# A change to a kernel

A Trainium2 kernel in raw Bass. Each change is traced through the code before it is run; then its result is given, and at the end why.

## The inputs

The reference program's inputs, by name, type and shape:

~~~text
L0_attn_x: float32 [16, 256, 256]
L0_attn_Wk: float32 [256, 256]
L0_attn_Wv: float32 [256, 256]
L0_attn_Wr: float32 [256, 256]
L0_attn_Wo: float32 [256, 256]
L0_attn_tm_k: float32 [1, 1, 256]
L0_attn_tm_v: float32 [1, 1, 256]
L0_attn_tm_r: float32 [1, 1, 256]
L0_attn_time_decay: float32 [256]
L0_attn_time_first: float32 [256]
L0_attn_ln_g: float32 [256]
L0_attn_ln_b: float32 [256]
L0_ffn_weight: float32 [256, 256]
L0_ffn_bias: float32 [256]
L1_attn_Wqa: float32 [256, 192]
L1_attn_q_ln_w: float32 [192]
L1_attn_Wqb: float32 [192, 3072]
L1_attn_Wkva: float32 [256, 128]
L1_attn_kv_ln_w: float32 [64]
L1_attn_Wkvb: float32 [64, 4096]
L1_attn_Wo: float32 [2048, 256]
L1_ffn_wq_gate: int32 [704, 256]
L1_ffn_s_gate: float32 [704]
L1_ffn_wq_up: int32 [704, 256]
L1_ffn_s_up: float32 [704]
L1_ffn_wq_down: int32 [256, 704]
L1_ffn_s_down: float32 [256]
L2_attn_W: float32 [256, 256]
L2_attn_g1: float32 [16]
L2_attn_g2: float32 [16]
L2_attn_g3: float32 [16]
L2_ffn_weight: float32 [256, 256]
L2_ffn_scale: float32 [256]
L2_ffn_expert_masks: float32 [32, 256, 256]
L2_ffn_router_w: float32 [32, 256]
L3_attn_w_qkv: float32 [768, 256]
L3_attn_b_qkv: float32 [768]
L3_attn_w_dense: float32 [256, 256]
L3_attn_b_dense: float32 [256]
L3_ffn_gate_w: float32 [16, 256]
L3_ffn_w_gate: float32 [16, 256, 176]
L3_ffn_w_up: float32 [16, 256, 176]
L3_ffn_w_down: float32 [16, 176, 256]
L3_ffn_sw_gate: float32 [256, 352]
L3_ffn_sw_up: float32 [256, 352]
L3_ffn_sw_down: float32 [352, 256]
~~~

## The kernel

This version passes the check below. Parts that the changes do not touch are left out, as marked.

~~~python
import numpy as np
import concourse.bass as bass
from concourse import mybir
from contextlib import ExitStack, contextmanager
F32 = mybir.dt.float32
BF16 = mybir.dt.bfloat16
I32 = mybir.dt.int32
U32 = mybir.dt.uint32
ALU = mybir.AluOpType
ACT = mybir.ActivationFunctionType
AX = mybir.AxisListType
P = 128
D = 256
DH = D // P
B, T = 16, 256
N = B * T
NT = N // P
# ... lines 18 to 21 left out
        self.eng, self.sem, self.per, self.base, self.n = eng, sem, per, 0, 0
    def start(self, t, at=0):
        self.base, self.n = t * self.per + at, 0
# ... lines 25 to 42 left out
class Core:
    def __init__(self, nc, dram, stack):
        self.nc, self.dram = nc, dram
        self.X = stack.enter_context(nc.sbuf_tensor("X", [P, NT, D], F32))
        self.ident = stack.enter_context(nc.sbuf_tensor("ident", [P, P], F32))
        self.identb = stack.enter_context(nc.sbuf_tensor("identb", [P, P], BF16))
        self.half = stack.enter_context(nc.sbuf_tensor("minus_half", [P, 64], F32))
        self.stats = stack.enter_context(nc.sbuf_tensor("bn_stats", [P, NT, 6], F32))
        self.mean = stack.enter_context(nc.sbuf_tensor("mean", [P, NT], F32))
        self.rstd = stack.enter_context(nc.sbuf_tensor("rstd", [P, NT], F32))
# ... lines 53 to 59 left out
        self.PS = stack.enter_context(nc.psum_tensor("banks", [P, 8, 512], F32))
    @contextmanager
    def stage(self, name):
        nc, sems = self.nc, []
        with ExitStack() as stack:
            def sb(tag, shape, dt=F32):
                return stack.enter_context(nc.sbuf_tensor(f"{name}_{tag}", shape, dt))
# ... lines 67 to 93 left out
        stats_done, own, var_ready, rstd_done = sem("stats"), sem("own"), sem("var"), sem("rstd")
# ... lines 95 to 118 left out
    nc, X, PS = core.nc, core.X, core.PS
# ... lines 120 to 127 left out
    nc, X, PS = core.nc, core.X, core.PS
    START = -1e38
    with core.stage("rw") as (sb, sem):
        W = sb("W", [P, 3, DH, D])
# ... lines 132 to 135 left out
        first = sb("first", [P, DH])
        negdecay = sb("negdecay", [P, DH, T])
        xn = sb("xn", [P, 2, TPB, D])
# ... lines 139 to 141 left out
        ex = sb("ex", [P, 2, 4, DH, T])
# ... lines 143 to 148 left out
        loaded, zeroed, edges, clamped = sem("loaded"), sem("zeroed"), sem("edges"), sem("clamped")
        exp_ready, weights_ready, xn_ready, xn_free = sem("expd"), sem("weights"), sem("xn_ready"), sem("xn_free")
        xt_ps, xt_ready, kvr_ready, r_free, kv_free = sem("xt_ps"), sem("xt_ready"), sem("kvr"), sem("r_free"), sem("kv_free")
        pp_ready, q_ready, args_dve, args_pool = sem("pp_ready"), sem("q_ready"), sem("args_d"), sem("args_p")
        exps_ready, scans_ready, e2v_ready, nd_ready = sem("exps"), sem("scans"), sem("e2v_ready"), sem("nd_ready")
# ... lines 154 to 337 left out
    nc, X, PS = core.nc, core.X, core.PS
# ... lines 339 to 346 left out
        loaded, w_ready, n_ready, ng_ready, rn_ready = (sem(x) for x in ("loaded", "w_ready", "n_ready", "ng_ready", "rn_ready"))
        rt_ps, rt_ready, y_ps, added, own = (sem(x) for x in ("rt_ps", "rt_ready", "y_ps", "added", "own"))
# ... lines 349 to 368 left out
                def add(t, u):
                    dve.wait_ge(y_ps, t + 1)
                    dve.tensor_tensor(out=X[:, bass.ds(t, 1), :], in0=X[:, bass.ds(t, 1), :], in1=PS[:, 2 + u, 0:D],
                                      op=ALU.add).then_inc(added, 1)
# ... lines 373 to 404 left out
                def front(t, u):
                    pe.wait_ge(rn_ready, t + 1)
                    for h in range(DH):
                        last = pe.transpose(PS[:, u, h * P:h * P + P], rn[:, u, h * P:h * P + P], core.ident[:, :])
                    last.then_inc(rt_ps, 1)
# ... lines 410 to 416 left out
def ahead(eng, n, first, body):
    first(0, 0)
    with eng.Fori(0, n // 2 - 1) as i:
        body(2 * i, 0, True)
        body(2 * i + 1, 1, True)
    body(n - 2, 0, True)
    body(n - 1, 1, False)
# ... lines 424 to 432 left out
    nc, X, PS = core.nc, core.X, core.PS
# ... lines 434 to 436 left out
        W = sb("W", [P, DH, D])
# ... lines 438 to 440 left out
        bias = sb("bias", [P, D])
        xn = sb("xn", [P, 2, D])
        xT = sb("xT", [P, 2, DH, P])
        loaded, ones_ready, part_ready, total_ps, w_ready = (sem(x) for x in ("loaded", "ones", "part", "total", "w_ready"))
        own, xn_ready, biased, xt_ps, xt_ready, y_ps, added = (
            sem(x) for x in ("own", "xn_ready", "biased", "xt_ps", "xt_ready", "y_ps", "added"))
# ... lines 447 to 484 left out
                def add(t, u):
                    dve.wait_ge(y_ps, t + 1)
                    dve.wait_ge(biased, t + 1)
                    dve.tensor_tensor(out=X[:, bass.ds(t, 1), :], in0=X[:, bass.ds(t, 1), :], in1=PS[:, 2 + u, 0:D],
                                      op=ALU.add).then_inc(added, 1)
# ... lines 490 to 510 left out
                def front(t, u):
                    pe.wait_ge(xn_ready, t + 1)
                    for h in range(DH):
                        last = pe.transpose(PS[:, u, h * P:h * P + P], xn[:, u, h * P:h * P + P], core.ident[:, :])
                    last.then_inc(xt_ps, 1)
# ... lines 516 to 524 left out
GT = 4
def blocks(hid):
    return [min(P, hid - at) for at in range(0, hid, P)]
def gated_ffn(core, tag, hid, prepare, router=None):
    nc, X, PS = core.nc, core.X, core.PS
# ... lines 530 to 536 left out
        xn = sb("xn", [P, 2, GT, D])
        xT = sb("xT", [P, 2, DH, GT * P])
# ... lines 539 to 542 left out
        xn_ready, xt_ps, xt_ready, gu_ps, silu_ready, h_ready, y_ps, added, lg_ps, lg_ready, n_stored, n_free = (
            sem(x) for x in ("xn_ready", "xt_ps", "xt_ready", "gu_ps", "silu", "h_ready", "y_ps", "added", "lg_ps",
                             "lg_ready", "n_stored", "n_free"))
# ... lines 546 to 656 left out
        load_g, load_u, load_d, own, gate_made = (sem(x) for x in ("load_g", "load_u", "load_d", "own", "gate_made"))
# ... lines 658 to 684 left out
HEADS = 16
NOPE, ROPE, VDIM = 128, 64, 128
QL, KL = 192, 64
# ... lines 688 to 690 left out
def latent_attention(core):
    with ExitStack() as keep:
        def sb(tag, shape, dt=F32):
            return keep.enter_context(core.nc.sbuf_tensor("la_" + tag, shape, dt))
# ... lines 695 to 701 left out
    nc, PS = core.nc, core.PS
# ... lines 703 to 711 left out
        loaded, loaded_o, own, prod_ps, prod_free, prod2_ps, rope_done = (
            sem(x) for x in ("loaded", "loaded_o", "own", "prod_ps", "prod_free", "prod2", "rope"))
# ... lines 714 to 761 left out
def latent_heads(core, q1, q2, out):
    nc, X, PS = core.nc, core.X, core.PS
# ... lines 764 to 769 left out
    with core.stage("lh") as (sb, sem):
# ... lines 771 to 774 left out
        mask = sb("mask", [P, P], BF16)
        xn = sb("xn", [P, TPB, D])
        xT = sb("xT", [P, DH, T])
# ... lines 778 to 787 left out
        KT = sb("KT", [P, 2, T])
# ... lines 789 to 791 left out
        QT = sb("QT", [P, 2, HEADS, T])
        negm = sb("negm", [P, 4])
# ... lines 794 to 797 left out
        rz = sb("rz", [P, 4])
# ... lines 799 to 803 left out
        S = {n: sem(n) for n in names}
        with nc.Block() as block:
# ... lines 806 to 815 left out
                def tokens(b):
                    pe.wait_ge(S["xn_ready"], b + 1)
                    for h in range(DH):
                        for k in range(TPB):
                            last = pe.transpose(PS[:, 5, h * T + k * P:h * T + k * P + P], xn[:, k, h * P:h * P + P],
                                                core.ident[:, :])
                    last.then_inc(S["xt_ps"], 1)
# ... lines 823 to 881 left out
                def output(b, g):
                    for k in range(TPB):
                        last = pe.matmul(PS[:, 7, k * D:k * D + D], oT[:, g % 2, k * P:k * P + P], out[:, g, :],
                                         start=(g == 0 and k == 0), stop=(g == PAIRS - 1 and k == TPB - 1),
                                         skip_group_check=True)
                    if g == PAIRS - 1:
                        last.then_inc(S["y_ps"], 1)
# ... lines 889 to 950 left out
                def finish(b, u):
                    pe.wait_ge(S["ot_ready"], PAIRS * b + PAIRS - 1)
                    turn_latents(b, PAIRS - 1)
                    output(b, PAIRS - 2)
                    pe.wait_ge(S["ot_ready"], PAIRS * b + PAIRS)
                    output(b, PAIRS - 1)
                overlapped(pe, B, first, body, finish)
            @block.scalar
            def _(act):
                link = Chain(act, S["own2"], 2 * TPB)
                def tokens(b):
                    act.wait_ge(S["xt_ps"], b + 1)
                    act.activation(xT[:, :, :], PS[:, 5, :].rearrange("p (h t) -> p h t", h=DH),
                                   ACT.Copy).then_inc(S["xt_ready"], 1)
# ... lines 965 to 979 left out
                def turned(b, u):
                    act.wait_ge(S["qct_ps"], b + 1)
                    act.activation(qc1[:, :], PS[:, 6, 0:T], ACT.Copy)
                    act.activation(qc2[:, :], PS[0:R2, 6, T:2 * T], ACT.Copy).then_inc(S["qct_ready"], 1)
                    act.wait_ge(S["kt_ps"], b + 1)
                    act.activation(KT[:, u, :], PS[:, 5, 0:T], ACT.Copy).then_inc(S["kt_ready"], 1)
# ... lines 986 to 990 left out
                def turn(b, u, i):
                    if i % 2 == 0:
                        k, j = i // 4, i % 4
                        act.wait_ge(S["qt_ps"], 8 * b + i + 1)
                        act.activation(QT[:, u, 4 * j:4 * j + 4, k * P:k * P + P],
                                       PS[:, 5, :].rearrange("p (h t) -> p h t", h=4), ACT.Copy).then_inc(S["qt_a"], 1)
                def exps(b, g):
# ... lines 998 to 1004 left out
                def first(b, u):
# ... lines 1006 to 1014 left out
                def body(b, u, prev, more):
# ... lines 1016 to 1075 left out
            def _(dve):
# ... lines 1077 to 1093 left out
                def turn(b, u, i):
                    if i % 2:
                        k, j = i // 4, i % 4
                        dve.wait_ge(S["qt_ps"], 8 * b + i + 1)
                        dve.tensor_copy(QT[:, u, 4 * j:4 * j + 4, k * P:k * P + P],
                                        PS[:, 6, :].rearrange("p (h t) -> p h t", h=4)).then_inc(S["qt_d"], 1)
                def maxima(b, g):
                    dve.wait_ge(S["s_ps"], PAIRS * b + g + 1)
                    dve.tensor_reduce(out=negm[:, 0:2], in_=PS[:, 0, :].rearrange("p (i t) -> p i t", i=2),
                                      axis=AX.X, op=ALU.max, negate=True)
                    link.start(b, g)
                    link(dve.tensor_reduce(out=negm[:, 2:4], in_=PS[:, 1, 0:T].rearrange("p (i t) -> p i t", i=2),
                                           axis=AX.X, op=ALU.max, negate=True))
                    dve.sem_inc(S["negm_ready"], 1)
                def finish_latents(b, g):
                    dve.wait_ge(S["o_ps"], PAIRS * b + g + 1)
                    o = PS[:, 4, 0:4 * W1].rearrange("p (q i c) -> p q i c", q=2, i=2)
                    dve.reciprocal(out=rz[:, :], in_=o[:, :, :, KL]).then_inc(S["rz_ready"], 1)
# ... lines 1112 to 1118 left out
                def add(b):
                    dve.wait_ge(S["y_ps"], b + 1)
                    t = TPB * b
                    dve.tensor_tensor(out=X[:, bass.ds(t, TPB), :], in0=X[:, bass.ds(t, TPB), :],
                                      in1=PS[:, 7, :].rearrange("p (k d) -> p k d", k=TPB), op=ALU.add).then_inc(S["added"], 1)
                def first(b, u):
                    normalise(b)
                    latents(b, u)
                    for i in range(8):
                        turn(b, u, i)
                    maxima(b, 0)
                def body(b, u, prev, more):
                    for g in range(PAIRS):
                        if g == 0 and more:
                            normalise(b + 1)
                        dve.wait_ge(S["pt_ps"], PAIRS * b + g + 1)
                        dve.tensor_copy(t1[:, g % 2, :, :],
                                        PS[:, 3, 0:T].rearrange("p (i t) -> p i t", i=2)).then_inc(S["pt_d"], 1)
                        if g + 1 < PAIRS:
                            maxima(b, g + 1)
                        elif more:
                            maxima(b + 1, 0)
                        if g == 1 and more:
                            latents(b + 1, 1 - u)
                        if more:
                            for i in TURNS.get(g, ((), ()))[0]:
                                turn(b + 1, 1 - u, i)
                        finish_latents(b, g)
                        if g >= 1:
                            turned_latents(b, g - 1)
                        elif prev:
                            turned_latents(b - 1, PAIRS - 1)
                        if g == 1 and prev:
                            add(b - 1)
                        if more:
                            for i in TURNS.get(g, ((), ()))[1]:
                                turn(b + 1, 1 - u, i)
                def finish(b, u):
                    turned_latents(b, PAIRS - 1)
# ... lines 1158 to 1164 stand in the diff
    at = h * P + P - HD - HD * (h % HPH)
    return padded[:, at:at + P]
def head_masks(pool, link, hmask):
    link(pool.memset(hmask[:, :], 1.0))
    link(pool.affine_select(out=hmask[:, :], in_=hmask[:, :], compare_op=ALU.is_ge, fill=0.0, base=0,
                            pattern=[[-HD, HPH]], channel_multiplier=1))
    link(pool.affine_select(out=hmask[:, :], in_=hmask[:, :], compare_op=ALU.is_ge, fill=0.0, base=HD - 1,
                            pattern=[[HD, HPH]], channel_multiplier=-1))
def mask_keys(pool, KTm, KT, hmask, half, n):
    return pool.tensor_tensor(out=KTm[:, half * HPH:half * HPH + HPH, :],
                              in0=KT[:, half:half + 1, :].broadcast_to([P, HPH, n]),
                              in1=hmask[:, :].rearrange("p (h t) -> p h t", t=1).broadcast_to([P, HPH, n]), op=ALU.mult)
def double_attention(core):
    nc, X, PS = core.nc, core.X, core.PS
    PAIRS = HEADS // 2
    statistics(core, "4", X, LN_EPS)
    with core.stage("da") as (sb, sem):
        WT = sb("WT", [P, DH, D])
        W = sb("W", [P, DH, D])
        g = sb("g", [P, 3, HEADS, HD])
        zero = sb("zero", [P, 2048])
        hmask = sb("hmask", [P, HPH])
        xn = sb("xn", [P, TPB, D])
        xT = sb("xT", [P, DH, T])
        w = sb("w", [P, TPB * HEADS, HD])
        sq = sb("sq", [P, TPB * HEADS, HD])
# ... lines 1191 to 1194 left out
        QT = sb("QT", [P, 2, DH, T])
        KT = sb("KT", [P, DH, T])
        KTm = sb("KTm", [P, 2, HEADS, T])
        negm = sb("negm", [P, 2, 2, TPB])
        z = sb("z", [P, 2, 2, TPB])
        rz = sb("rz", [P, 2, 2, TPB])
        ex = sb("ex", [P, 2, 2, TPB, T])
        diag = sb("diag", [P, 2, 2, TPB, P])
        G = sb("G", [P, 2, 2, TPB, T])
        yT = sb("yT", [P, DH, T])
        S = {n: sem(n) for n in (
            "loaded padded zeroed stored hmade xn_ready xt_ps xt_ready w_ps w_ready sq_ready ms_ready rs_ready n_ready "
            "qk_ready v_ready qt_ps qt_ready kt_ps kt_ready km_ready s_ps negm_ready exp_done diag_ready pt_ps g_ready "
            "y_ps y_ready out_ps added own ownr").split()}
        with nc.Block() as block:
            @block.sync
            def _(sp):
                sp.dma_start(WT[:, :, :], core.dram["W2T"].rearrange("(h p) e -> p h e", p=P)).then_inc(S["loaded"], 16)
                sp.dma_start(W[:, :, :], core.dram["W2"].rearrange("(h p) e -> p h e", p=P)).then_inc(S["loaded"], 16)
# ... lines 1214 to 1220 left out
            def _(pe):
                pe.wait_ge(S["loaded"], 3 * 16)
                def tokens(b):
                    pe.wait_ge(S["xn_ready"], b + 1)
                    for h in range(DH):
                        for k in range(TPB):
                            last = pe.transpose(PS[:, 7, h * T + k * P:h * T + k * P + P], xn[:, k, h * P:h * P + P],
                                                core.ident[:, :])
                    last.then_inc(S["xt_ps"], 1)
                def project(b):
# ... lines 1231 to 1236 left out
                def turn(b, a, ready):
                    for h in range(DH):
                        for k in range(TPB):
                            last = pe.transpose(PS[:, 7, h * T + k * P:h * T + k * P + P], q[:, a, k, h * P:h * P + P],
                                                core.ident[:, :])
                    last.then_inc(ready, 1)
                def output(b):
# ... lines 1244 to 1249 left out
                def scores(b, u, c):
# ... lines 1251 to 1258 left out
                def first(b, u):
# ... lines 1260 to 1268 left out
                def body(b, u, prev, more):
# ... lines 1270 to 1315 left out
                def finish(b, u):
                    pe.wait_ge(S["added"], b)
                    output(b)
                overlapped(pe, B, first, body, finish)
            @block.scalar
            def _(act):
                act.sem_inc(S["y_ready"], 1)
# ... lines 1323 to 1325 left out
                def heads_of(half, b):
                    act.wait_ge(S["y_ps"], 2 * b + half + 1)
                    act.activation(yT[:, half, :], PS[:, 6, 0:T], ACT.Copy).then_inc(S["y_ready"], 1)
                def exps(b, c):
# ... lines 1330 to 1332 left out
                    for i in range(2):
                        for k in range(TPB):
                            last = act.activation(ex[:, w_, i, k, :], PS[:, 2 * w_ + i, k * T:k * T + T], ACT.Exp,
                                                  bias=negm[:, w_, i, k:k + 1], accum_out=z[:, w_, i, k:k + 1])
                    last.then_inc(S["exp_done"], 1)
                def first(b, u):
# ... lines 1339 to 1343 left out
                    for i in range(2):
                        for k in range(TPB):
                            last = act.activation(ex[:, 0, i, k, :], PS[:, i, k * T:k * T + T], ACT.Exp,
                                                  bias=negm[:, 0, i, k:k + 1], accum_out=z[:, 0, i, k:k + 1])
# ... lines 1348 to 1367 left out
                def finish(b, u):
                    heads_of(1, b)
# ... lines 1370 to 1424 left out
                def maxima(b, c):
                    w_ = c % 2
                    dve.wait_ge(S["s_ps"], PAIRS * b + c + 1)
                    dve.tensor_reduce(out=negm[:, w_, :, :].rearrange("p i k -> p (i k)"),
                                      in_=PS[:, 2 * w_:2 * w_ + 2, :].rearrange("p i (k t) -> p (i k) t", k=TPB),
                                      axis=AX.X, op=ALU.max, negate=True).then_inc(S["negm_ready"], 1)
# ... lines 1431 to 1449 left out
                def add(b):
                    dve.wait_ge(S["out_ps"], b + 1)
                    t = TPB * b
                    dve.tensor_tensor(out=X[:, bass.ds(t, TPB), :], in0=X[:, bass.ds(t, TPB), :],
                                      in1=PS[:, 7, :].rearrange("p (k d) -> p k d", k=TPB), op=ALU.add).then_inc(S["added"], 1)
                def first(b, u):
                    normalise(b)
                    squares(b)
                    queries(b)
                    maxima(b, 0)
                    maxima(b, 1)
                    diagonals(b, 0)
# ... lines 1462 to 1480 left out
                def finish(b, u):
                    add(b)
# ... lines 1483 to 1487 left out
def masked_experts(core):
    nc = core.nc
    statistics(core, "5", core.X, LN_EPS)
    with ExitStack() as keep:
        def sb(tag, shape, dt=F32):
            return keep.enter_context(nc.sbuf_tensor("me_" + tag, shape, dt))
# ... lines 1494 to 1505 left out
    nc, X, PS = core.nc, core.X, core.PS
    with core.stage("rl") as (sb, sem):
        R = sb("R", [P, DH, EXPERTS])
        xn = sb("xn", [P, 2, D])
        xT = sb("xT", [P, 2, DH, P])
        loaded, xn_ready, kept, xt_ps, xt_ready, lg_ps, lg_free = (
            sem(x) for x in ("loaded", "xn_ready", "kept", "xt_ps", "xt_ready", "lg_ps", "lg_free"))
# ... lines 1513 to 1535 left out
                def front(t, u):
                    act.wait_ge(xt_ps, t + 1)
                    act.activation(xT[:, u, :, :], PS[:, u, 0:D].rearrange("p (h t) -> p h t", h=DH),
                                   ACT.Copy).then_inc(xt_ready, 1)
# ... lines 1540 to 1546 left out
                def front(t, u):
                    pe.wait_ge(xn_ready, t + 1)
                    for h in range(DH):
                        last = pe.transpose(PS[:, u, h * P:h * P + P], xn[:, u, h * P:h * P + P], core.ident[:, :])
                    last.then_inc(xt_ps, 1)
# ... lines 1552 to 1559 left out
    nc, X, PS = core.nc, core.X, core.PS
# ... lines 1561 to 1566 left out
        before = sb("before", [P, P], BF16)
# ... lines 1568 to 1572 left out
        first = sb("first", [P, NT])
# ... lines 1574 to 1582 left out
        S = {n: sem(n) for n in "made x_stored x_loaded shifted exp_done hot_ready count_ps own table_ready table_stored table_loaded".split()}
# ... lines 1584 to 1677 left out
def expert_tiles(core, rows, slot, expert):
    nc, PS = core.nc, core.PS
    ROUND = 1.5 * 2.0 ** 23
    NB = 4
    with core.stage("et") as (sb, sem):
        wq = sb("wq", [P, DH, D])
        scale = sb("scale", [P, D])
        x = sb("x", [P, NB, D])
        mask = sb("mask", [P, NB, DH, D])
        Wm = sb("Wm", [P, 2, DH, D])
        xT = sb("xT", [P, 2, DH, P])
        y = sb("y", [P, NB, D])
        S = {n: sem(n) for n in "w_loaded own w_ready scattered free wm_ready xt_ps xt_ready y_ps y_read wm_free".split()}
# ... lines 1691 to 1697 left out
        with nc.Block() as block:
# ... lines 1699 to 1723 left out
            def _(dve):
# ... lines 1725 to 1734 left out
                def step(i, k):
                    s = NB * i + k
                    dve.wait_ge(S["xt_ps"], s + 1)
                    dve.tensor_copy(xT[:, k % 2, :, :], PS[:, k % 2, 0:D].rearrange("p (h t) -> p h t", h=DH)).then_inc(S["xt_ready"], 1)
                    dve.wait_ge(S["y_ps"], s + 1)
# ... lines 1740 to 1743 left out
            def _(pe):
                def front(i, k):
                    pe.wait_ge(x_in[k], 16 * i + 16)
                    for h in range(DH):
                        last = pe.transpose(PS[:, k % 2, h * P:h * P + P], x[:, k, h * P:h * P + P], core.ident[:, :])
                    last.then_inc(S["xt_ps"], 1)
                def back(i, k):
                    s = NB * i + k
                    pe.wait_ge(S["xt_ready"], s + 1)
# ... lines 1753 to 1757 left out
                    last.then_inc(S["y_ps"], 1)
# ... lines 1759 to 1763 left out
            def _(act):
# ... lines 1765 to 1767 left out
                def step(i, k):
                    s = NB * i + k
                    act.wait_ge(S["y_ps"], s + 1)
                    act.wait_ge(y_out[k], 16 * i + 16)
                    act.activation(y[:, k, :], PS[:, 2 + k % 2, 0:D], ACT.Copy).then_inc(S["y_read"], 1)
# ... lines 1773 to 1777 left out
def collect_top1(core, rows, slot_x, weight_x, Xc):
    nc, X = core.nc, core.X
    with core.stage("ct") as (sb, sem):
        fetched = [sem(f"fetched{k}") for k in range(4)]
        with nc.Block() as block:
            @block.gpsimd
            def _(pool):
                for t in range(NT):
                    pool.indirect_dma_start(out=rows[:, t, :], out_offset=None, in_=core.slots_y[:, :],
                                            in_offset=bass.IndirectOffsetOnAxis(ap=slot_x[:, t:t + 1], axis=0)).then_inc(fetched[t // 8], 16)
            @block.vector
            def _(dve):
                for k in range(4):
                    dve.wait_ge(fetched[k], 8 * 16)
                    with dve.Fori(8 * k, 8 * k + 8) as t:
                        dve.scalar_tensor_tensor(out=X[:, bass.ds(t, 1), :], in0=rows[:, bass.ds(t, 1), :],
                                                 scalar=weight_x[:, bass.ds(t, 1)], in1=Xc[:, bass.ds(t, 1), :],
                                                 op0=ALU.mult, op1=ALU.add)
def crossed_attention(core):
# ... lines 1797 to 1839 stand in the diff
                link(pool.affine_select(out=m, in_=m, compare_op=ALU.is_ge, fill=-1e30, base=0,
                                        pattern=[[0, G4], [-B, TL], [0, B]], channel_multiplier=1))
# ... lines 1842 to 1847 stand in the diff
                in_pairs(pool, NT, step)
            @block.tensor
# ... lines 1850 to 2032 stand in the diff
SHARED = 352
CAP = P
def routed_experts(core):
    nc = core.nc
    statistics(core, "7", core.X, LN_EPS)
    with ExitStack() as keep:
        def sb(tag, shape, dt=F32):
            return keep.enter_context(nc.sbuf_tensor("re_" + tag, shape, dt))
        R = sb("R", [P, DH, E4])
        logits = sb("logits", [P, NT, E4])
        place = sb("place", [P, E4], I32)
        weight = sb("weight", [P, E4])
# ... lines 2045 to 2052 left out
        loaded, zeroed = sem("loaded"), sem("zeroed")
# ... lines 2054 to 2069 left out
def route_top4(core, logits, place, weight):
    nc, X, PS = core.nc, core.X, core.PS
    C = 6
    with core.stage("r4") as (sb, sem):
# ... lines 2074 to 2106 left out
        S = {n: sem(n) for n in "made shifted exp_done masks_ready chosen_ready rank_ps own tell_ready hit_ready hit_used told_ps x_stored".split()}
        with nc.Block() as block:
# ... lines 2109 to 2134 left out
            def _(pe):
# ... lines 2136 to 2149 left out
                pe.matmul(PS[:, 1, 0:E4 * C], zero[:, :], zero[:, 0:E4 * C], start=False, stop=True,
                          skip_group_check=True).then_inc(S["told_ps"], 1)
# ... lines 2152 to 2232 left out
    nc, PS = core.nc, core.PS
# ... lines 2234 to 2236 left out
        xT = sb("xT", [P, 2, DH, P])
# ... lines 2238 to 2243 left out
        S = {n: sem(n) for n in "w_used g_used xt_ps xt_ready gu_ps silu mid_ready mt_ps mt_ready y_ps y_ready y_free own added copied".split()}
# ... lines 2245 to 2336 left out
        core = Core(nc, dram, stack)
# ... lines 2338 to 2347 left out
        loaded = sem("loaded")
# ... lines 2349 to 2400 left out
    half = lambda w: np.concatenate([w[..., 0::2], w[..., 1::2]], -1)
# ... lines 2402 to 2437 left out
    arrays, dram = {}, {}
# ... lines 2439 to 2441 left out
        dram[name] = nc.dram_tensor(f"in_{name}_dram", a.shape, mybir.dt.from_np(a.dtype), kind="ExternalInput").ap()
# ... lines 2443 to 2450 left out
~~~

## The check

Each version is built for the chip and then run in the instruction-level simulator with its race detector on. The run must end, and the outputs must be finite and agree with the reference within bounds. A version can fail by a data race, a semaphore race, a deadlock, NaN or inf, wrong values, a read of memory that it has not written, or a refusal by the build. The simulator fills memory that was never written with NaN and refuses most reads of bytes that still belong to an earlier tile.

## Change 1, to the kernel above

~~~diff
--- before.py
+++ after.py
@@ -1158,7 +1158,6 @@
                     add(b)
                 overlapped(dve, B, first, body, finish)
 HD = 16
-PAD = 32
 HPH = P // HD
 SLOTS = NT + 32
 def head_window(padded, h):
@@ -1797,43 +1796,46 @@
     nc, X, PS = core.nc, core.X, core.PS
     G4 = 4
     NG4 = HEADS // G4
-    V1 = HD + 1
     statistics(core, "6", X, LN_EPS)
     with core.stage("ca") as (sb, sem):
         W = sb("W", [P, DH, 3 * D])
-        bias = sb("bias", [P, 3, HEADS, HD])
+        bias = sb("bias", [P, 3, D])
         Wo = sb("Wo", [P, DH, D])
         bias_o = sb("bias_o", [P, D])
         mask = sb("mask", [P, G4, TL, B], BF16)
-        xn = sb("xn", [P, 2, D])
-        xT = sb("xT", [P, 2, DH, P])
-        q = sb("q", [P, 2, 2, HEADS, PAD])
-        v = sb("v", [P, 2, HEADS, V1])
-        QT = sb("QT", [P, 2, 2, NG4, P])
+        hmask = sb("hmask", [P, HPH])
+        xn = sb("xn", [P, D])
+        xT = sb("xT", [P, DH, P])
+        qk = sb("qk", [P, 2, D])
+        v = sb("v", [P, 2, HEADS * P + P - HD])
+        QT = sb("QT", [P, 2, DH, P])
+        KT = sb("KT", [P, 2, DH, P])
+        KTm = sb("KTm", [P, 2, HEADS, P])
         negm = sb("negm", [P, 2, G4])
+        z = sb("z", [P, 2, G4])
+        rz = sb("rz", [P, 2, G4])
         ex = sb("ex", [P, 2, G4, P])
-        eT = sb("eT", [P, 2, G4, P])
-        rz = sb("rz", [P, 2, HEADS])
-        y = sb("y", [P, 2, D])
+        diag = sb("diag", [P, 2, G4, P])
+        PT = sb("PT", [P, 2, G4, P])
         yT = sb("yT", [P, 2, DH, P])
         S = {n: sem(n) for n in (
-            "loaded padded scaled masked xn_ready biased xt_ps xt_ready qkv_ps qkv_ready qt_ps qt_a qt_d s_ps negm_ready "
-            "exp_done et_ps et_ready o_ps y_ready yt_ps yt_ready out_ps added own own2 ownm").split()}
+            "loaded padded masked hmade ownm xn_ready biased xt_ps xt_ready qkv_ps qkv_ready qt_ps kt_ps qt_ready kt_ready "
+            "km_ready s_ps negm_ready exp_done diag_ready pt_ps pt_ready y_ps y_ready out_ps added own").split()}
         with nc.Block() as block:
             @block.sync
             def _(sp):
                 sp.dma_start(W[:, :, :], core.dram["w_qkvT"].rearrange("(h p) e -> p h e", p=P)).then_inc(S["loaded"], 16)
-                sp.dma_start(bias[:, :, :, :], core.dram["b_qkv"].rearrange("p (a h d) -> p a h d", a=3, h=HEADS)).then_inc(S["loaded"], 16)
+                sp.dma_start(bias[:, :, :], core.dram["b_qkv"].rearrange("p (a d) -> p a d", a=3)).then_inc(S["loaded"], 16)
                 sp.dma_start(Wo[:, :, :], core.dram["w_denseT"].rearrange("(h p) e -> p h e", p=P)).then_inc(S["loaded"], 16)
                 sp.dma_start(bias_o[:, :], core.dram["b_dense"]).then_inc(S["loaded"], 16)
             @block.gpsimd
             def _(pool):
-                pool.memset(q[:, :, :, :, :], 0.0).then_inc(S["padded"], 1)
-                pool.memset(v[:, :, :, HD:V1], 1.0).then_inc(S["padded"], 1)
+                pool.memset(v[:, :, :], 0.0).then_inc(S["padded"], 1)
+                head_masks(pool, Chain(pool, S["hmade"], 3), hmask)
                 link = Chain(pool, S["ownm"], 4)
                 m = mask[:, :, :, :]
                 link(pool.memset(m, 0.0))
-                link(pool.affine_select(out=m, in_=m, compare_op=ALU.is_ge, fill=-1e4 * HD ** 0.5, base=0,
+                link(pool.affine_select(out=m, in_=m, compare_op=ALU.is_ge, fill=-1e4, base=0,
                                         pattern=[[0, G4], [-B, TL], [-1, B]], channel_multiplier=1))
                 link(pool.affine_select(out=m, in_=m, compare_op=ALU.is_ge, fill=-1e30, base=B - 1,
                                         pattern=[[0, G4], [B, TL], [0, B]], channel_multiplier=-1))
@@ -1842,6 +1844,13 @@
                 pool.sem_inc(S["masked"], 1)
                 pool.wait_ge(S["loaded"], 4 * 16)
                 def step(t, u):
+                    pool.wait_ge(S["kt_ready"], t + 1)
+                    for c in range(NG4):
+                        r = slice(G4 * c % HPH, G4 * c % HPH + G4)
+                        pool.tensor_tensor(out=KTm[:, u, G4 * c:G4 * c + G4, :],
+                                           in0=KT[:, u, c // 2:c // 2 + 1, :].broadcast_to([P, G4, P]),
+                                           in1=hmask[:, r].rearrange("p (h t) -> p h t", t=1).broadcast_to([P, G4, P]),
+                                           op=ALU.mult).then_inc(S["km_ready"], 1)
                     pool.wait_ge(S["xn_ready"], t + 1)
                     pool.tensor_tensor(out=X[:, bass.ds(t, 1), :], in0=X[:, bass.ds(t, 1), :], in1=bias_o[:, :],
                                        op=ALU.add).then_inc(S["biased"], 1)
@@ -1850,183 +1859,184 @@
             def _(pe):
                 pe.wait_ge(S["loaded"], 4 * 16)
                 pe.wait_ge(S["masked"], 1)
-                def tokens(t, u):
+                def tokens(t):
                     pe.wait_ge(S["xn_ready"], t + 1)
                     for h in range(DH):
-                        last = pe.transpose(PS[:, 0, h * P:h * P + P], xn[:, u, h * P:h * P + P], core.ident[:, :])
+                        last = pe.transpose(PS[:, 5, h * P:h * P + P], xn[:, h * P:h * P + P], core.ident[:, :])
                     last.then_inc(S["xt_ps"], 1)
-                def project(t, u):
+                def project(t):
                     pe.wait_ge(S["xt_ready"], t + 1)
-                    for bank, at, n in ((1, 0, 2 * D), (2, 2 * D, D)):
+                    for bank, at, n in ((6, 0, 2 * D), (7, 2 * D, D)):
                         for h in range(DH):
-                            last = pe.matmul(PS[:, bank, 0:n], xT[:, u, h, :], W[:, h, at:at + n], start=(h == 0), stop=(h == DH - 1))
+                            last = pe.matmul(PS[:, bank, 0:n], xT[:, h, :], W[:, h, at:at + n], start=(h == 0), stop=(h == DH - 1))
                     last.then_inc(S["qkv_ps"], 1)
-                def heads(t, u):
+                def heads(t):
                     pe.wait_ge(S["qkv_ready"], t + 1)
-                    for a in range(2):
-                        for c in range(NG4):
-                            last = pe.transpose(PS[:, 1 + a, c * P:c * P + P], q[:, u, a, G4 * c:G4 * c + G4, :], core.ident[:, :])
-                        last.then_inc(S["qt_ps"], 1)
+                    for a, ready in ((1, S["kt_ps"]), (0, S["qt_ps"])):
+                        for h in range(DH):
+                            last = pe.transpose(PS[:, 5, (a * DH + h) * P:(a * DH + h) * P + P], qk[:, a, h * P:h * P + P],
+                                                core.ident[:, :])
+                        last.then_inc(ready, 1)
                 def scores(t, u, c):
-                    w = c % 2
-                    pe.wait_ge(S["exp_done"], NG4 * t + c + 1)
-                    pe.matmul(PS[:, 3 + w, :], core.identb[:, :], mask[:, :, :, :], start=True, stop=False, skip_group_check=True)
-                    r = slice(c * PAD, c * PAD + PAD)
-                    for i in range(G4):
-                        last = pe.matmul(PS[:, 3 + w, i * P:i * P + P], QT[r, u, 0, i, :], QT[r, u, 1, i, :],
-                                         start=False, stop=(i == G4 - 1), skip_group_check=True)
-                    last.then_inc(S["s_ps"], 1)
-                def turn(t, u, c):
-                    w = c % 2
-                    pe.wait_ge(S["exp_done"], NG4 * t + c + 3)
-                    pe.wait_ge(S["et_ready"], NG4 * t + c + 1)
-                    for i in range(G4):
-                        last = pe.transpose(PS[:, 5 + w, i * P:i * P + P], ex[:, w, i, :], core.ident[:, :])
-                    last.then_inc(S["et_ps"], 1)
-                def mix(t, u, c):
-                    w = c % 2
-                    pe.wait_ge(S["et_ready"], NG4 * t + c + 3)
                     if c == 0:
-                        pe.wait_ge(S["added"], t + 1)
-                    for i in range(G4):
-                        h = G4 * i + c
-                        last = pe.matmul(PS[:, 7, h * V1:h * V1 + V1], eT[:, w, i, :], v[:, u, h, :], start=True, stop=True)
-                    if c == NG4 - 1:
-                        last.then_inc(S["o_ps"], 1)
+                        pe.wait_ge(S["qt_ready"], t + 1)
+                    pe.wait_ge(S["km_ready"], NG4 * t + c + 1)
+                    pe.matmul(PS[:, c % 2, :], core.identb[:, :], mask[:, :, :, :], start=True, stop=False)
+                    pe.matmul(PS[:, c % 2, :], QT[:, u, c // 2, :], KTm[:, u, G4 * c:G4 * c + G4, :],
+                              start=False, stop=True).then_inc(S["s_ps"], 1)
                 def output(t, u):
-                    pe.wait_ge(S["y_ready"], t + 2)
-                    for h in range(DH):
-                        last = pe.transpose(PS[:, 7, h * P:h * P + P], y[:, u, h * P:h * P + P], core.ident[:, :])
-                    last.then_inc(S["yt_ps"], 1)
-                    pe.wait_ge(S["yt_ready"], t + 1)
+                    pe.wait_ge(S["y_ready"], 2 * t + 3)
                     for h in range(DH):
                         last = pe.matmul(PS[:, 7, 0:D], yT[:, u, h, :], Wo[:, h, :], start=(h == 0), stop=(h == DH - 1))
                     last.then_inc(S["out_ps"], 1)
-                def front(t, u):
-                    tokens(t, u)
-                    project(t, u)
-                    heads(t, u)
-                def body(t, u, more):
-                    pe.wait_ge(S["qt_a"], t + 1)
-                    pe.wait_ge(S["qt_d"], t + 1)
-                    if more:
-                        tokens(t + 1, 1 - u)
+                def first(t, u):
+                    tokens(t)
+                    project(t)
+                    heads(t)
                     scores(t, u, 0)
-                    scores(t, u, 1)
-                    if more:
-                        project(t + 1, 1 - u)
-                    turn(t, u, 0)
-                    scores(t, u, 2)
-                    mix(t, u, 0)
-                    if more:
-                        heads(t + 1, 1 - u)
-                    turn(t, u, 1)
-                    scores(t, u, 3)
-                    mix(t, u, 1)
-                    for c in (2, 3):
-                        turn(t, u, c)
-                        mix(t, u, c)
+                def body(t, u, prev, more):
+                    for c in range(NG4):
+                        n, w = NG4 * t + c, c % 2
+                        if c + 1 < NG4:
+                            scores(t, u, c + 1)
+                        elif more:
+                            scores(t + 1, 1 - u, 0)
+                        if c == 0 and more:
+                            tokens(t + 1)
+                        if c == 1 and more:
+                            heads(t + 1)
+                        if c == 2 and prev:
+                            output(t - 1, 1 - u)
+                        pe.wait_ge(S["diag_ready"], n + 1)
+                        for i in range(G4):
+                            last = pe.matmul(PS[:, 2 + w, i * P:i * P + P], ex[:, w, i, :], diag[:, w, i, :],
+                                             start=True, stop=True)
+                        last.then_inc(S["pt_ps"], 1)
+                        if c == 0 and more:
+                            if prev:
+                                pe.wait_ge(S["added"], t - 1 + 1)
+                            project(t + 1)
+                        if c % 2 == 0:
+                            pe.wait_ge(S["y_ready"], 2 * t + c // 2 + 1)
+                        pe.wait_ge(S["pt_ready"], n + 1)
+                        for i in range(G4):
+                            h = G4 * c + i
+                            last = pe.matmul(PS[:, 4, 0:P], head_window(v[:, u, :], h), PT[:, w, i, :],
+                                             start=(h % HPH == 0), stop=(h % HPH == HPH - 1))
+                        if c % 2:
+                            last.then_inc(S["y_ps"], 1)
+                def finish(t, u):
+                    pe.wait_ge(S["added"], t + 1)
                     output(t, u)
-                ahead(pe, NT, front, body)
+                overlapped(pe, NT, first, body, finish)
             @block.scalar
             def _(act):
-                act.sem_inc(S["exp_done"], 2)
-                def tokens(t, u):
+                act.sem_inc(S["y_ready"], 1)
+                def tokens(t):
                     act.wait_ge(S["xt_ps"], t + 1)
-                    act.activation(xT[:, u, :, :], PS[:, 0, 0:D].rearrange("p (h t) -> p h t", h=DH),
+                    act.activation(xT[:, :, :], PS[:, 5, 0:D].rearrange("p (h t) -> p h t", h=DH),
                                    ACT.Copy).then_inc(S["xt_ready"], 1)
                 def heads(t, u):
-                    act.wait_ge(S["qt_ps"], 2 * t + 1)
-                    act.activation(QT[:, u, 0, :, :], PS[:, 1, :].rearrange("p (c t) -> p c t", c=NG4),
-                                   ACT.Copy).then_inc(S["qt_a"], 1)
+                    act.wait_ge(S["kt_ps"], t + 1)
+                    act.wait_ge(S["qt_ps"], t + 1)
+                    act.activation(KT[:, u, :, :], PS[:, 5, D:2 * D].rearrange("p (h t) -> p h t", h=DH),
+                                   ACT.Copy).then_inc(S["kt_ready"], 1)
+                    act.activation(QT[:, u, :, :], PS[:, 5, 0:D].rearrange("p (h t) -> p h t", h=DH),
+                                   ACT.Copy, scale=HD ** -0.5).then_inc(S["qt_ready"], 1)
                 def exps(t, c):
                     w = c % 2
                     act.wait_ge(S["negm_ready"], NG4 * t + c + 1)
                     for i in range(G4):
-                        last = act.activation(ex[:, w, i, :], PS[:, 3 + w, i * P:i * P + P], ACT.Exp,
-                                              bias=negm[:, w, i:i + 1], scale=HD ** -0.5)
+                        last = act.activation(ex[:, w, i, :], PS[:, w, i * P:i * P + P], ACT.Exp,
+                                              bias=negm[:, w, i:i + 1], accum_out=z[:, w, i:i + 1])
                     last.then_inc(S["exp_done"], 1)
-                def front(t, u):
-                    tokens(t, u)
+                def heads_of(half, t, u):
+                    act.wait_ge(S["y_ps"], 2 * t + half + 1)
+                    act.activation(yT[:, u, half, :], PS[:, 4, 0:P], ACT.Copy).then_inc(S["y_ready"], 1)
+                def first(t, u):
+                    tokens(t)
                     heads(t, u)
-                def body(t, u, more):
-                    if more:
-                        tokens(t + 1, 1 - u)
                     exps(t, 0)
-                    exps(t, 1)
-                    exps(t, 2)
-                    if more:
-                        heads(t + 1, 1 - u)
-                    exps(t, 3)
-                    act.wait_ge(S["yt_ps"], t + 1)
-                    act.activation(yT[:, u, :, :], PS[:, 7, 0:D].rearrange("p (h t) -> p h t", h=DH),
-                                   ACT.Copy).then_inc(S["yt_ready"], 1)
-                ahead(act, NT, front, body)
+                def body(t, u, prev, more):
+                    for c in range(NG4):
+                        if c == 0 and prev:
+                            heads_of(1, t - 1, 1 - u)
+                        if c == 2:
+                            heads_of(0, t, u)
+                        if c == 0 and more:
+                            tokens(t + 1)
+                        act.wait_ge(S["pt_ps"], NG4 * t + c + 1)
+                        act.activation(PT[:, c % 2, :, :], PS[:, 2 + c % 2, :].rearrange("p (i t) -> p i t", i=G4),
+                                       ACT.Copy).then_inc(S["pt_ready"], 1)
+                        if c == 1 and more:
+                            heads(t + 1, 1 - u)
+                        if c + 1 < NG4:
+                            exps(t, c + 1)
+                        elif more:
+                            exps(t + 1, 0)
+                def finish(t, u):
+                    heads_of(1, t, u)
+                overlapped(act, NT, first, body, finish)
             @block.vector
             def _(dve):
-                link, link2 = Chain(dve, S["own"], NG4), Chain(dve, S["own2"], 1)
+                link = Chain(dve, S["own"], NG4)
                 dve.sem_inc(S["added"], 1)
-                dve.sem_inc(S["et_ready"], 2)
-                dve.sem_inc(S["y_ready"], 1)
                 dve.wait_ge(S["loaded"], 4 * 16)
-                dve.wait_ge(S["padded"], 2)
-                def tokens(t, u):
-                    dve.tensor_scalar(out=xn[:, u, :], in0=X[:, bass.ds(t, 1), :], scalar1=core.mean[:, bass.ds(t, 1)],
+                dve.wait_ge(S["padded"], 1)
+                def tokens(t):
+                    dve.tensor_scalar(out=xn[:, :], in0=X[:, bass.ds(t, 1), :], scalar1=core.mean[:, bass.ds(t, 1)],
                                       scalar2=core.rstd[:, bass.ds(t, 1)], op0=ALU.subtract,
                                       op1=ALU.mult).then_inc(S["xn_ready"], 1)
                 def project(t, u):
                     dve.wait_ge(S["qkv_ps"], t + 1)
-                    dve.tensor_tensor(out=q[:, u, :, :, 0:HD],
-                                      in0=PS[:, 1, :].rearrange("p (a h d) -> p a h d", a=2, h=HEADS),
-                                      in1=bias[:, 0:2, :, :], op=ALU.add)
-                    dve.tensor_tensor(out=v[:, u, :, 0:HD], in0=PS[:, 2, 0:D].rearrange("p (h d) -> p h d", h=HEADS),
-                                      in1=bias[:, 2, :, :], op=ALU.add).then_inc(S["qkv_ready"], 1)
-                def heads(t, u):
-                    dve.wait_ge(S["qt_ps"], 2 * t + 2)
-                    dve.tensor_copy(QT[:, u, 1, :, :], PS[:, 2, :].rearrange("p (c t) -> p c t", c=NG4)).then_inc(S["qt_d"], 1)
-                def front(t, u):
-                    tokens(t, u)
-                    project(t, u)
-                    heads(t, u)
+                    dve.tensor_tensor(out=qk[:, :, :], in0=PS[:, 6, :].rearrange("p (a d) -> p a d", a=2),
+                                      in1=bias[:, 0:2, :], op=ALU.add)
+                    own = v[:, u, 0:HEADS * P].rearrange("p (h c) -> p h c", h=HEADS)[:, :, P - HD:P]
+                    dve.tensor_tensor(out=own, in0=PS[:, 7, 0:D].rearrange("p (h d) -> p h d", h=HEADS),
+                                      in1=bias[:, 2, :].rearrange("p (h d) -> p h d", h=HEADS),
+                                      op=ALU.add).then_inc(S["qkv_ready"], 1)
                 def maxima(t, c):
+                    dve.wait_ge(S["s_ps"], NG4 * t + c + 1)
+                    dve.tensor_reduce(out=negm[:, c % 2, :], in_=PS[:, c % 2, :].rearrange("p (i t) -> p i t", i=G4),
+                                      axis=AX.X, op=ALU.max, negate=True).then_inc(S["negm_ready"], 1)
+                def diagonals(t, c):
                     w = c % 2
-                    dve.wait_ge(S["s_ps"], NG4 * t + c + 1)
-                    link(dve.tensor_reduce(out=negm[:, w, :], in_=PS[:, 3 + w, :].rearrange("p (i t) -> p i t", i=G4),
-                                           axis=AX.X, op=ALU.max, negate=True))
-                    dve.tensor_scalar(out=negm[:, w, :], in0=negm[:, w, :], scalar1=HD ** -0.5, scalar2=None,
-                                      op0=ALU.mult).then_inc(S["negm_ready"], 1)
-                def turned(t, c):
-                    w = c % 2
-                    dve.wait_ge(S["et_ps"], NG4 * t + c + 1)
-                    dve.tensor_copy(eT[:, w, :, :], PS[:, 5 + w, :].rearrange("p (i t) -> p i t", i=G4)).then_inc(S["et_ready"], 1)
-                def body(t, u, more):
-                    if more:
-                        tokens(t + 1, 1 - u)
-                    link.start(t)
-                    maxima(t, 0)
-                    maxima(t, 1)
-                    if more:
-                        project(t + 1, 1 - u)
-                    turned(t, 0)
-                    maxima(t, 2)
-                    if more:
-                        heads(t + 1, 1 - u)
-                    turned(t, 1)
-                    maxima(t, 3)
-                    turned(t, 2)
-                    turned(t, 3)
-                    o = PS[:, 7, 0:HEADS * V1].rearrange("p (h d) -> p h d", h=HEADS)
-                    dve.wait_ge(S["o_ps"], t + 1)
-                    link2.start(t)
-                    link2(dve.reciprocal(out=rz[:, u, :], in_=o[:, :, HD]))
-                    dve.tensor_tensor(out=y[:, u, :].rearrange("p (h d) -> p h d", h=HEADS), in0=o[:, :, 0:HD],
-                                      in1=rz[:, u, :].rearrange("p (h d) -> p h d", d=1).broadcast_to([P, HEADS, HD]),
-                                      op=ALU.mult).then_inc(S["y_ready"], 1)
+                    dve.wait_ge(S["exp_done"], NG4 * t + c + 1)
+                    link.start(t, c)
+                    link(dve.reciprocal(out=rz[:, w, :], in_=z[:, w, :]))
+                    for i in range(G4):
+                        last = dve.tensor_scalar(out=diag[:, w, i, :], in0=core.ident[:, :], scalar1=rz[:, w, i:i + 1],
+                                                 scalar2=None, op0=ALU.mult)
+                    last.then_inc(S["diag_ready"], 1)
+                def add(t):
                     dve.wait_ge(S["out_ps"], t + 1)
                     dve.wait_ge(S["biased"], t + 1)
                     dve.tensor_tensor(out=X[:, bass.ds(t, 1), :], in0=X[:, bass.ds(t, 1), :], in1=PS[:, 7, 0:D],
                                       op=ALU.add).then_inc(S["added"], 1)
-                ahead(dve, NT, front, body)
+                def first(t, u):
+                    tokens(t)
+                    project(t, u)
+                    maxima(t, 0)
+                    diagonals(t, 0)
+                def body(t, u, prev, more):
+                    for c in range(NG4):
+                        if c == 0 and more:
+                            tokens(t + 1)
+                        if c + 1 < NG4:
+                            maxima(t, c + 1)
+                        elif more:
+                            maxima(t + 1, 0)
+                        if c == 2 and prev:
+                            add(t - 1)
+                        if c + 1 < NG4:
+                            diagonals(t, c + 1)
+                        elif more:
+                            diagonals(t + 1, 0)
+                        if c == 0 and more:
+                            project(t + 1, 1 - u)
+                def finish(t, u):
+                    add(t)
+                overlapped(dve, NT, first, body, finish)
 E4 = 16
 TOP = 4
 INTER = 176
~~~

### Trace

1. The hunks, in order.
- `PAD = 32` is removed.
- Stage "ca" buffers: `q`, padded `QT`, `eT`, `y` and `V1` go. `hmask`, `qk`, wide `v`, `QT`, `KT`, `KTm`, `z`, `diag` and `PT` come, and `xn` and `xT` become single. The semaphore list is rewritten.
- Sync: `bias` is loaded as `[P, 3, D]`.
- Pool: `v` is zeroed, `hmask` is built, the mask fill becomes -1e4, and `KTm` is made in four pieces per tile.
- PE: banks 0/1 hold scores, 2/3 the turned probabilities, 4 the mix, 5 the transposes, 6/7 the projection, and 7 also the output.
- ScalarE: it copies `KT`, `QT`, `PT` and `yT`, and runs `exps` with `accum_out=z`.
- VectorE: `maxima`, `diagonals`, `project`, `add`. All three use `overlapped`, whose body is left out; its arguments match the form other stages use: `first`, bodies with `prev`/`more`, `finish`.

2. Names and space. Each `S[...]` key used is in the new list: `hmade`, `ownm`, `km_ready`, `diag_ready`, `pt_ready` and the rest. The removed `own2`, `qt_a`, `et_ready`, `scaled` and `yt_ps` have no printed use left in the stage. The printed uses of `PAD` and `V1` all go with the hunk. The largest tiles are `v`, 2*2160*4 = 17,280 bytes, and `KTm`, 16,384. The stage comes to about 70 KB beside 32 KB of `X`, far below about 208 KiB.

3. Do the windows of `v` fit? `head_window` starts at h*128 + 112 - 16*(h%8). For h=0 that is 112..240, for h=7 896..1024, for h=8 1136..1264, and for h=15 1920..2048; the width is 2160. The own data of head h sits at h*128+112..h*128+128, so it lands at window column 16*(h%8), and the next head's data (from 240 for h=0) stays outside. The remainder is zero through `pool.memset(v[:, :, :], 0.0)`, which `dve.wait_ge(S["padded"], 1)` orders before the first `project`. PE reads `v` only after `qkv_ready`.

4. Is the algebra right? `hmask[p,h]` is 1 for 0 <= p-16h <= 15. Piece c takes mask columns 4c%8 = 0, 4, 0, 4 and KT half c//2 = 0, 0, 1, 1, so `KTm` holds heads 4c..4c+3. The scores matmul contracts the same half of `QT`, giving [queries, 4*128] = 512 columns, one bank. `ex` as stationary with `diag` moving gives [keys, queries] scaled by 1/z. Mixing the `v` window with `PT` gives channels by queries, eight heads per half, which is the layout of `yT`. Scaling Q by `HD ** -0.5` replaces the scale in Exp and in the fill: bf16 of -1e4 is -9984, and the old -4e4 rounded to -39936, a quarter of which is -9984. `negm` is now taken from scaled scores, so its separate multiply is rightly gone.

5. Accumulation groups. The Trainium skill on PSUM says a first matmul clears bits over the whole bank and written quadrants. Scores have one group per bank, covering it whole. Banks 2/3 have single start/stop matmuls, so cleared bits hurt nothing. Bank 4 holds one group over h%8 = 0..7, spanning c=0 and c=1; between them PE touches banks 0, 2, 3, 5, 6 and 7 only. Nothing clears it.

6. Scores banks. At body c, `scores(t, u, c + 1)` writes the bank last read by exps c-1. PE has already passed `diag_ready` for c-1, which follows `exp_done` for c-1. At c=0, bank 1 was read by exps(t-1,3), and body(t-1) c=3 waited on its diagonal. At c=3, bank 0 was covered by c=2. VectorE's maxima read precedes `negm_ready`.

7. Bank 5 and the single buffers. `tokens(t+1)` follows `scores(t,·,0)`, which waited on `qt_ready` t+1, behind both ScalarE reads of bank 5. `heads(t+1)` waits on `qkv_ready` t+2, which rests on `project` and thus `xt_ready`. ScalarE waits for both `kt_ps` and `qt_ps`, so it never reads while PE writes the other half. `xn` is rewritten by VectorE after `qkv_ps` t+1. `xT` is rewritten after `xt_ps` t+2, behind project(t) in PE order. `qk` is rewritten after `qkv_ps` t+2, behind heads(t). The Trainium skill says matmuls start and complete in program order, so these close.

8. Bank 7 has two users. `added` starts at 1, and add(t) makes it t+2.
- Body t c=0 waits for t, meaning add(t-2) has finished, before project(t+1) writes.
- At c=2, output(t-1) needs VectorE's V read finished; `heads(t+1)` at c=1 waited on `qkv_ready` t+2.
- Last trip, t=31: there is no project and so no `added` wait. Can output(30) hit add(29)'s read? add(29) sits in VectorE body 30 at c=2. PE body 31 c=0 waits on `diag_ready` 125, whose instructions come later (body 30, c=3) on VectorE's strict FIFO queue, behind `add`. Closed.
- `finish` waits for 32, which add(30) supplies.

9. Bank 4 and `y_ready`. It starts at 1. Before c=0 the wait is 2t+1, reached by heads_of(1,t-1); before c=2 it is 2t+2, reached by heads_of(0,t). output(t-1) waits 2(t-1)+3 = 2t+1. For t=0 the initial 1 serves. In `finish`, 2*31+3 = 65 = 1+64. Counts agree.

10. Double buffers.
- `ex[w]` is overwritten by exps c+1 after ScalarE waited `pt_ps` for c, so matmul c-1 is over. `z[w]` was read before `diag_ready` c-1, hence also over.
- `diag[w]` for c+1 follows `exp_done` c+1, which follows `pt_ps` c.
- `PT[w]` for c follows `pt_ps` c, behind mix c-2. Bank 2+w for c follows `pt_ready` c-2.
- `negm[w]` for c+1 follows diagonals(c), which waited on `exp_done` c.
- `KTm[u]` and `QT[u]` for t+2 are written after heads(t+2), behind all scores of t. `KT[u]` was read before `km_ready`, which those scores waited on. `v[u]` and `yT[u]` sit behind mix and output in PE order.
- `rz` is written through `link`, whose `own` counter is based at 4t+c. The new scalar read by `tensor_scalar` therefore has the semaphore that the Trainium skill on VectorE demands; `Chain`'s call itself is left out, but its use is that of the other stages.

11. Can it deadlock? A middle trip, c=0: VectorE does tokens(t+1); PE scores 1, then tokens; ScalarE heads_of(1,t-1), tokens; PE turns n after `diag_ready` n (issued a step before), projects; ScalarE copies `PT`, exps 1; VectorE diagonals 1, project. c=1: PE scores 2, heads(t+1), turn 1, mix; ScalarE copies, takes heads(t+1), then exps 2; VectorE maxima 2 and diagonals 2. c=2: PE scores 3, output(t-1), turn 2; VectorE maxima 3, add(t-1), diagonals 3; ScalarE heads_of(0,t) needs `y_ps` 2t+1, given at c=1. c=3: scores(t+1,0) needs `km_ready` 4t+5; Pool's step t+1 makes these before its `xn_ready` wait, after `kt_ready` from c=1. No cycle. First trip: tokens, project, heads, scores, exps, diagonals follow in that order.

12. Pool and `X`. The bias add waits on `xn_ready` t+1, so the normalise read of X[t] is over; `add` waits `biased` t+1. Four `km_ready` increments per tile match 4t+c+1. `hmask` is built under `Chain(..., 3)` with three links, read by Pool itself. Pool touches only SBUF. Every VectorE two-input op has at most one PSUM operand.

13. Weighing. Values, counts and buffer turns all close. The riskiest access is output(30) into bank 7 without an `added` wait, closed by `pe.wait_ge(S["diag_ready"], n + 1)`. What remains are the hidden `overlapped`, `Chain` and any unseen use of `PAD`. The forecast is a pass.

Verdict before the run: it passes the check (chance of passing: 88 in 100).

### Result

The version passed the check.

## Why change 1 passed

A near version failed with a data race:

~~~text
RaceCondition: Single-core race (core 0)
WRITE(ca_KT) without proper synchronization with prior op READ(ca_KT) which is Pool instruction #724, but this WRITE is only synchronized with Pool instructions through #723.
Prior Instruction I-8932 :  PL TensorTensor out=[dt.float32@ca_KTm_set+1536:[[4096, 128], [1, 512]]] in=[dt.float32@ca_KT_set+128:[[256, 128], [0, 4], [1, 128]], dt.float32@ca_hmask_set+4:[[8, 128], [1, 4], [0, 128]]] op=AluOpType.mult  update:S[ca_km_ready]++1
[cut]
~~~

From that version to this one:

~~~diff
--- before.py
+++ after.py
@@ -1810,5 +1810,5 @@
         v = sb("v", [P, 2, HEADS * P + P - HD])
         QT = sb("QT", [P, 2, DH, P])
-        KT = sb("KT", [P, DH, P])
+        KT = sb("KT", [P, 2, DH, P])
         KTm = sb("KTm", [P, 2, HEADS, P])
         negm = sb("negm", [P, 2, G4])
@@ -1849,5 +1849,5 @@
                         r = slice(G4 * c % HPH, G4 * c % HPH + G4)
                         pool.tensor_tensor(out=KTm[:, u, G4 * c:G4 * c + G4, :],
-                                           in0=KT[:, c // 2:c // 2 + 1, :].broadcast_to([P, G4, P]),
+                                           in0=KT[:, u, c // 2:c // 2 + 1, :].broadcast_to([P, G4, P]),
                                            in1=hmask[:, r].rearrange("p (h t) -> p h t", t=1).broadcast_to([P, G4, P]),
                                            op=ALU.mult).then_inc(S["km_ready"], 1)
@@ -1940,5 +1940,5 @@
                     act.wait_ge(S["kt_ps"], t + 1)
                     act.wait_ge(S["qt_ps"], t + 1)
-                    act.activation(KT[:, :, :], PS[:, 5, D:2 * D].rearrange("p (h t) -> p h t", h=DH),
+                    act.activation(KT[:, u, :, :], PS[:, 5, D:2 * D].rearrange("p (h t) -> p h t", h=DH),
                                    ACT.Copy).then_inc(S["kt_ready"], 1)
                     act.activation(QT[:, u, :, :], PS[:, 5, 0:D].rearrange("p (h t) -> p h t", h=DH),
~~~

The tightest reuse is `KT`. ScalarE runs `heads(t + 1, 1 - u)` at c=1 of body t. Its latest evidence about Pool comes through PE's `heads(t + 1)`, issued after `scores(t, u, 2)`, whose wait is `km_ready` 4t+3. That covers three of Pool's four reads of `KT` for tile t. The fourth is waited on only by `scores(t, u, 3)`, at c=2.

The near version kept one `KT`. Its message fits: I-8932 writes `ca_KTm` at +1536 (12*128, heads 12 to 15), and reads `ca_KT` at +128 and `hmask` at +4. That is piece c=3, #724, while the write is ordered only through #723. The writer is cut from the message; it is likely `act.activation(KT[:, :, :], ...)`.

Here `KT = sb("KT", [P, 2, DH, P])` and `KT[:, u, :, :]` send tile t+1 to the other half. The same half is rewritten for t+2, after `kt_ps` t+3 from PE body t+1. By then PE has passed `pe.wait_ge(S["km_ready"], NG4 * t + c + 1)` with c=3, which is 4t+4, so all four reads are done.

The deciding rule, from the message and the code, is that an overwrite must be ordered after the last read of the old bytes.

On a chip. No chip run of this version is shown, and a pass in the simulator leaves that open.

The trace in hindsight. The forecast was right. Step 10 decided it: `KT[u]` for t+2 lies behind all scores of t, which waited on every `km_ready` of tile t. The trace did not single this out; step 13 ranked output(30) as the riskiest access.

Step 5 is false in "between them PE touches banks 0, 2, 3, 5, 6 and 7 only". Between the c=0 and c=1 mixes PE writes banks 0, 5 and 3; the turn into bank 2 and `project` come before the c=0 mix. Bank 4 is still untouched, so its conclusion holds.

The run settles the doubts about the hidden `overlapped`, `Chain` and `PAD` for this check. Steps 1 and 6 to 11 rested on the assumed form of `overlapped`, and steps 10 and 12 on `Chain`.

To carry over. When one engine reads a buffer in several pieces and another refills it a tile ahead, find the highest piece count that the refill's wait chain has passed. If it stops before the last piece, as 4t+3 of 4t+4 does here, the refill must go to another half or wait for the last piece.
